# A change to a kernel

A Trainium2 kernel in raw Bass. Each change is traced through the code before it is run; then its result is given, and at the end why.

## The inputs

From the reference program:

~~~python
kernel_name = 'mk_gnn_ffn_d1_gnn_r8_1b92e5'
~~~

The reference program's inputs, by name, type and shape:

~~~text
x: float32 [6250, 256]
src: int32 [100000]
dst: int32 [100000]
edge_attr_64: float32 [100000, 64]
edge_weight: float32 [100000]
L0_gnn_Wq: float32 [256, 256]
L0_gnn_bq: float32 [256]
L0_gnn_Wk: float32 [256, 256]
L0_gnn_bk: float32 [256]
L0_gnn_Wv: float32 [256, 256]
L0_gnn_bv: float32 [256]
L0_gnn_We: float32 [64, 32]
L0_gnn_be: float32 [32]
L0_gnn_Wo: float32 [256, 256]
L0_gnn_bo: float32 [256]
L0_gnn_ln1_g: float32 [256]
L0_gnn_ln1_b: float32 [256]
L0_gnn_ln2_g: float32 [256]
L0_gnn_ln2_b: float32 [256]
L0_gnn_W1: float32 [256, 1024]
L0_gnn_b1: float32 [1024]
L0_gnn_W2: float32 [1024, 256]
L0_gnn_b2: float32 [256]
L0_gnn_alpha: float32 [1]
L0_gnn_beta: float32 [1]
L0_ffn_gamma: float32 [256]
L0_ffn_beta: float32 [256]
L0_ffn_Wr: float32 [256, 8]
L0_ffn_br: float32 [8]
L0_ffn_W1: float32 [8, 256, 512]
L0_ffn_b1: float32 [8, 512]
L0_ffn_W2: float32 [8, 512, 256]
L0_ffn_b2: float32 [8, 256]
~~~

## The kernel

This version passes the check below. Parts that the changes do not touch are left out, as marked.

~~~python
import concourse.bass as bass
from concourse import mybir
from contextlib import ExitStack
P = 128
N, D, H, ED, FF = 6250, 256, 8, 64, 1024
DH = D // H
E = 100000
NE, EH = 8, 512
EPS = 1e-5
TILES = -(-N // P)
LAST = N - (TILES - 1) * P
ROWS = TILES * P
RUN = 784
CH = 8
CHUNKS = RUN // CH
TAIL = E - (P - 1) * RUN
ACC = D + H
BIG = 1e38
PADNODE = 8191
GT = 4
GROUPS = TILES // GT
GC = FF // P
HC = EH // P
A_SPLIT = 112
EC = CH * P
CE = CHUNKS * EC
LASTP = (E - (CHUNKS - 1) * EC) // CH
VC = 4
SR = 64
SE = SR * P
# ... lines 31 to 36 stand in the diff
class Chain:
    def __init__(self, engine, sem):
        self.engine, self.sem, self.base, self.n = engine, sem, 0, 0
    def step(self, instruction):
        instruction.then_inc(self.sem, 1)
        self.n += 1
    def wait(self, hold=False):
        self.engine.wait_ge(self.sem, self.base + self.n)
        if hold:
            self.engine.nop(nofuse=True)
    def link(self, instruction):
        self.step(instruction)
        self.wait()
    def enter(self, i, per_turn):
        self.start = self.base + self.n
        self.base, self.n, self.per = self.start + i * per_turn, 0, per_turn
    def leave(self, turns):
        assert self.n == self.per, (self.n, self.per)
        self.base, self.n = self.start + turns * self.per, 0
def gnn_moe_program(nc, x, src, dst, ef, ew, Wq, bq, Wk, bk, Wv, bv, We, be, Wo, bo, g1, b1n, g2, b2n,
# ... lines 57 to 61 left out
    score_rows = nc.dram_tensor("score_rows", [CE, H], f32)
# ... lines 63 to 65 left out
    exp_rows = nc.dram_tensor("exp_rows", [SLABS * SE, H], f32)
    sum_rows = nc.dram_tensor("sum_rows", [SLABS * SE, ACC], f32)
    ring_rows = nc.dram_tensor("ring_rows", [AHEAD * SE, ACC], f32)
    carry_rows = nc.dram_tensor("carry_rows", [SLABS * P + 1, ACC], f32)
    with ExitStack() as ctx:
        def sb(name, shape, dt=f32):
            return ctx.enter_context(nc.sbuf_tensor(name, shape, dt))
        def sem(name):
            return ctx.enter_context(nc.semaphore(name))
# ... lines 75 to 119 left out
        cut = edges[:, 3 * RUN:4 * RUN + 1]
# ... lines 121 to 146 left out
        end_i = sb("end_i", [P, TILES + GT], i32)
        ring_i = sb("ring_i", [P, TILES + GT], i32)
# ... lines 149 to 156 left out
        SC = RUN * H
        arena = sb("arena", [P, 3 * SC + 4 * CH * D])
        S = arena[:, 0:SC]
        Fm = arena[:, SC:2 * SC]
        Mm = arena[:, 2 * SC:3 * SC]
        o = 3 * SC
        q_ring = [arena[:, o + r * CH * D:o + (r + 1) * CH * D] for r in range(2)]
        k_ring = [arena[:, o + (2 + r) * CH * D:o + (3 + r) * CH * D] for r in range(2)]
        m1_sb = arena[:, SC:SC + NE * 2 * EH].rearrange("p (e k n) -> p e k n", e=NE, k=2)
        m2_sb = arena[:, SC + NE * 2 * EH:SC + NE * (2 * EH + HC * D)].rearrange("p (e c n) -> p e c n", e=NE, c=HC)
        assert NE * (2 * EH + HC * D) <= 2 * SC + 2 * CH * D
        hid = [arena[:, r * HC * 512:(r + 1) * HC * 512].rearrange("p (c n) -> p c n", c=HC) for r in range(2)]
        x3T = arena[:, 2 * HC * 512:2 * HC * 512 + 2 * GT * P].rearrange("p (k n) -> p k n", k=2)
        got = arena[:, 2 * HC * 512 + 2 * GT * P:2 * HC * 512 + 2 * GT * P + GT * ACC].rearrange("p (t n) -> p t n", t=GT)
        assert 2 * HC * 512 + 2 * GT * P + GT * ACC <= SC
        hidg = arena[:, o + 2 * CH * D:o + 4 * CH * D].rearrange("p (c n) -> p c n", c=GC)
        win_hot = [Fm[:, r * EC:(r + 1) * EC] for r in range(2)]
        dst_row = [Fm[:, (2 + r) * EC:(3 + r) * EC].bitcast(i32) for r in range(2)]
        count_junk = qkv[:, 0:2, :].rearrange("p r n -> p (r n)")[:, 0:EC]
        k4_ring = [arena[:, o + r * CH * D:o + (r + 1) * CH * D] for r in range(4)]
        q_win = [Fm[:, 4 * EC + r * D:4 * EC + (r + 1) * D] for r in range(2)]
        assert 4 * EC + 2 * D <= SC
        dst_slab = Fm[:, 2 * RUN:2 * RUN + SLABS * SR].bitcast(i32)
        first_diag = Fm[0:CHUNKS, 2 * RUN + SLABS * SR:2 * RUN + SLABS * SR + CHUNKS]
        src_c = Mm[:, 0:RUN].bitcast(i32)
        zrow = Mm[:, RUN:RUN + D]
        win_all = Mm[:, RUN + D + 512:RUN + D + 512 + 3 * CHUNKS]
        win_node = win_all.rearrange("p (c j) -> p c j", j=3)
        node_split = Mm[:, RUN + D + 512 + 3 * CHUNKS:RUN + D + 512 + 6 * CHUNKS]
        zeros = Mm[:, RUN + D:RUN + D + 512]
        sc_out = [Mm[:, RUN + r * CH * H:RUN + (r + 1) * CH * H] for r in range(2)]
# ... lines 188 to 206 left out
        ps = ctx.enter_context(nc.psum_tensor("ps", [P, 8 * 512], f32))
# ... lines 208 to 212 left out
        dve_steps = sem("dve_steps")
# ... lines 214 to 247 left out
        first_ps = sem("first_ps")
        q_ps = sem("q_ps")
        q_used = sem("q_used")
        score_out = [sem("score_out0"), sem("score_out1")]
        score_in = sem("score_in")
        pad_stored = sem("pad_stored")
        small_ps = sem("small_ps")
        end_ready = sem("end_ready")
        exp_in = sem("exp_in")
        late_ready = sem("late_ready")
# ... lines 258 to 263 stand in the diff
        row_ready = sem("row_ready")
        row_ps = sem("row_ps")
        masks_ready = sem("masks_ready")
        carry_ps = sem("carry_ps")
        carry_ready = sem("carry_ready")
        carry_stored = sem("carry_stored")
        end_idx = sem("end_idx")
        exp_done = sem("exp_done")
        v_in = [sem("v_in0"), sem("v_in1")]
        v_used = sem("v_used")
# ... lines 274 to 276 left out
        got_in = sem("got_in")
# ... lines 278 to 301 left out
        STEP_STEPS = 2 + VC - 1
        SLAB_STEPS = 2 + VS * STEP_STEPS + 2
# ... lines 304 to 308 left out
        def _(sp):
# ... lines 310 to 315 left out
            sp.sem_inc(out_stored, 16)
            for j, w in enumerate((Wq, Wk, Wv)):
                sp.dma_start(wqkv[:, :, j * D:(j + 1) * D], w.rearrange("(c p) n -> p c n", p=P)).then_inc(const_ld, 16)
            for j, b in enumerate((bq, bk, bv)):
# ... lines 320 to 339 left out
            with sp.Fori(0, TURNS1) as g:
# ... lines 341 to 362 left out
            with sp.If(slow > 0):
# ... lines 364 to 367 left out
                with sp.Fori(0, half_tail - 1) as i:
# ... lines 369 to 372 left out
                with sp.Fori(half_tail - 1, CHUNKS // 2 - 1) as i:
# ... lines 374 to 377 left out
            with sp.Else():
                def chunk_in(c, par, np_):
                    w = CH * ED
                    sp.dma_start(efb[0:np_, par, :], ef[bass.ds(c * EC, np_ * CH), :].rearrange("(p r) d -> p (r d)", p=np_)).then_inc(ef_ld[par], 16)
                def dst_in(c, par, n):
                    sp.dma_start(dst_row[par][:, 0:n], dst[bass.ds(c * EC, n)].partition_broadcast(P)).then_inc(dstrow_ld[par], 16)
                def win_in(c, par):
                    first = sp.value_load(dst[bass.ds(c * EC, 1)].rearrange("(o n) -> o n", o=1), min_val=0, max_val=N - 1)
                    sp.dma_start(q_win[par], q_rows[bass.ds(first, P), :]).then_inc(qwin_ld[par], 16)
# ... lines 387 to 390 left out
                sp.dma_start(src_c[:, 0:(CHUNKS - 1) * CH].rearrange("p (c j) -> p c j", j=CH),
                             src[0:(CHUNKS - 1) * EC].rearrange("(c p j) -> p c j", p=P, j=CH)).then_inc(srcc_ld, 16)
                sp.dma_start(src_c[0:LASTP, (CHUNKS - 1) * CH:RUN], src[(CHUNKS - 1) * EC:E].rearrange("(p j) -> p j", j=CH)).then_inc(srcc_ld, 16)
                for par in range(2):
                    chunk_in(par, par, P)
                    dst_in(par, par, EC)
                    win_in(par, par)
                def turn(c, par, np_):
                    sp.wait_ge(efT_ps, c + 1)
                    chunk_in(c + 2, par, np_)
                    sp.wait_ge(hot_ready, c + 1)
                    sp.nop(nofuse=True)
                    dst_in(c + 2, par, np_ * CH)
                    sp.wait_ge(q_ps, 2 * c + 2)
                    sp.nop(nofuse=True)
                    win_in(c + 2, par)
                    scores_go(c, par)
# ... lines 408 to 414 stand in the diff
                turn(CHUNKS - 3, 1, LASTP)
                scores_go(CHUNKS - 2, 0)
# ... lines 417 to 423 stand in the diff
            full, part = SLAB_TAIL // SR, SLAB_TAIL % SR
            last_slab = src[(SLABS - 1) * SE:E]
            sp.dma_start(src_all[0:full, (SLABS - 1) * SR:SLABS * SR], last_slab[0:full * SR].rearrange("(p j) -> p j", j=SR)).then_inc(src_ld, 16)
            sp.dma_start(src_all[full:full + 1, (SLABS - 1) * SR:(SLABS - 1) * SR + part], last_slab[full * SR:SLAB_TAIL].rearrange("(p j) -> p j", p=1)).then_inc(src_ld, 16)
            def exp_slab(n):
                if not (isinstance(n, int) and n == 0):
                    sp.wait_ge(run_ready, n * VS)
                sp.dma_start(ex_slab, exp_rows[bass.ds(n * SE, SE), :].rearrange("(p r) h -> p (r h)", p=P)).then_inc(ex_ld, 16)
            def sums_out(n, k, rows):
                sp.wait_ge(run_ready, n * VS + k + 1)
                rows = rows.rearrange("(p r) a -> p (r a)", p=P)
                sp.dma_start(rows[:, k * (VC * ACC):(k + 1) * (VC * ACC)],
                             sums[:, k % 2, :, :].rearrange("p t a -> p (t a)")).then_inc(run_stored[k % 2], 16)
            def carry_out(n):
                sp.wait_ge(carry_ready, n + 1)
                sp.dma_start(carry_rows[bass.ds(n * P, P), :], carry).then_inc(carry_stored, 16)
            def slab(n, rows):
                exp_slab(n)
                for k in range(VS):
                    sums_out(n, k, rows)
                carry_out(n)
            sp.wait_ge(exp_stored, 16)
            sp.wait_ge(zero_stored, 48)
            sp.wait_ge(late_known, 1)
# ... lines 448 to 457 stand in the diff
                x_tiles(xb, g, nt, xr_ld)
            def rows_out(g, nt):
                sp.wait_ge(y_done, (g + 1) * NE + 1)
                if nt == GT:
                    sp.dma_start(out[bass.ds(g * (GT * P), GT * P), :].rearrange("(t p) d -> p t d", p=P), yo[:, :, :]).then_inc(out_stored, 16)
                else:
                    sp.dma_start(out[(TILES - 1) * P:N, :], yo[0:LAST, 0, :]).then_inc(out_stored, 16)
            def beside(g, r, steps_out, first=False, last=False):
                with sp.If(late_slabs > 0):
                    pass
                with sp.Else():
                    if first:
                        exp_slab(g + AHEAD)
                    for k in steps_out:
# ... lines 472 to 480 stand in the diff
                node_in(g + 2, GT)
                beside(g, r, range(6, VS))
                rows_out(g, GT)
                beside(g, r, (), last=True)
            assert (SLABS - AHEAD) % AHEAD == 1
            with sp.Fori(0, (SLABS - AHEAD) // AHEAD) as i:
                for r in range(AHEAD):
                    turn_beside(AHEAD * i + r, r)
            turn_beside(SLABS - AHEAD - 1, 0)
            for g in range(SLABS - AHEAD, TURNS1):
# ... lines 491 to 497 left out
        def _(pool):
# ... lines 499 to 520 left out
            with pool.Fori(0, GROUPS) as g:
# ... lines 522 to 528 left out
            def gather(dst_t, table, par, j, s):
                pool.indirect_dma_start(dst_t, None, table[:, :], bass.IndirectOffsetOnAxis(ap=gat_i[:, par, j:j + 1], axis=0)).then_inc(s, 16)
            pool.wait_ge(path_known, 1)
            slow = pool.value_load(slow_i[0:1, 0:1], min_val=0, max_val=CHUNKS)
            with pool.If(slow > 0):
                with pool.Fori(0, CHUNKS // 2) as i:
# ... lines 535 to 545 left out
            with pool.Else():
# ... lines 547 to 563 left out
                with pool.Fori(1, CHUNKS // 4) as i:
                    for slot in range(4):
                        k_chunk(4 * i + slot, slot, P)
                k_chunk(CHUNKS - 2, 0, P)
                k_chunk(CHUNKS - 1, 1, LASTP)
                pool.sem_inc(idx_ready, CHUNKS - 1)
            pool.wait_ge(src_ld, 16 * (SLABS + 1))
            pool.nop(nofuse=True)
            def v_rows_in(n, k):
                c, par = n * VS + k, k % 2
                pool.wait_ge(v_used, c + 1)
                pool.nop(nofuse=True)
                pool.tensor_copy(gat_i[:, par, 0:VC], src_all[:, bass.ds(n * SR + k * VC, VC)]).then_inc(idx_ready, 1)
                pool.wait_ge(idx_ready, 2 * CHUNKS + c + 1)
# ... lines 578 to 617 stand in the diff
            def weight_power(g, nt):
                pool.wait_ge(var_ready, n0 + g * 4 + 4)
                nc.gpsimd.tensor_tensor(tv[:, 3, 0:nt], ebase[:, 0:nt], tv[:, 2, 0:nt], ALU.pow).then_inc(rstd_ready, 1)
            def powers(g, nt):
                for j in range(3):
                    norm_power(g, j, nt)
                weight_power(g, nt)
            def sums_used(g):
                pool.wait_ge(attn_ready, g + 1)
                pool.nop(nofuse=True)
            def beside(g, ks):
                with pool.If(late_slabs > 0):
                    pass
                with pool.Else():
# ... lines 632 to 640 stand in the diff
                beside(g, range(8, 14))
                norm_power(g + 1, 1, GT)
                norm_power(g + 1, 2, GT)
                beside(g, range(14, VS))
                weight_power(g + 1, GT)
                sums_used(g + 1)
                ends(g + 2, GT)
            for g in range(SLABS - AHEAD, TURNS1):
                powers(g + 1, GT)
                sums_used(g + 1)
                ends(g + 2, GT if g + 2 < GROUPS else 1)
            powers(GROUPS, 1)
        @block.scalar
        def _(act):
# ... lines 655 to 661 left out
            act.dma_start(dst_slab[:, 0:(SLABS - 1) * SR].rearrange("p (s j) -> p s j", j=SR),
                          dst[0:(SLABS - 1) * SE].rearrange("(s p j) -> p s j", p=P, j=SR)).then_inc(edge_ld, 16)
            last_slab = dst[(SLABS - 1) * SE:E]
            act.dma_start(dst_slab[0:full, (SLABS - 1) * SR:SLABS * SR], last_slab[0:full * SR].rearrange("(p j) -> p j", j=SR)).then_inc(edge_ld, 16)
            act.dma_start(dst_slab[full:full + 1, (SLABS - 1) * SR:(SLABS - 1) * SR + part], last_slab[full * SR:SLAB_TAIL].rearrange("(p j) -> p j", p=1)).then_inc(edge_ld, 16)
            with nc.allow_non_contiguous_dma(reason="the first and last destination of each chunk, once"):
                act.dma_start(span_i[0:CHUNKS, 0:1], dst[0:(CHUNKS - 1) * EC + 1:EC].rearrange("(p o) -> p o", o=1)).then_inc(edge_ld, 16)
                act.dma_start(span_i[0:CHUNKS - 1, 1:2], dst[EC - 1:(CHUNKS - 1) * EC:EC].rearrange("(p o) -> p o", o=1)).then_inc(edge_ld, 16)
            act.dma_start(span_i[CHUNKS - 1:CHUNKS, 1:2], dst[E - 1:E].rearrange("(p o) -> p o", o=1)).then_inc(edge_ld, 16)
            act.dma_start(q_rows[ROWS:ROWS + P, :], zrow[:, :]).then_inc(pad_stored, 16)
            zw = (SLABS * SE - CE) * H // P
            assert zw <= 512
            act.dma_start(exp_rows[CE:SLABS * SE, :].rearrange("(p r) h -> p (r h)", p=P), zeros[:, 0:zw]).then_inc(zero_stored, 16)
# ... lines 675 to 681 left out
            def qkv_group(g, nt):
# ... lines 683 to 685 left out
                for t in range(nt):
                    n = g * GT + t
                    act.wait_ge(qkv_ready, n + 1)
                    for j, rows_t in enumerate((q_rows, k_rows, v_rows)):
                        act.dma_start(rows_t[bass.ds(n * P, P), :], qkv[:, t % 2, j * D:(j + 1) * D]).then_inc(qkv_stored[t % 2], 16)
            with act.Fori(0, GROUPS) as g:
# ... lines 692 to 695 left out
            with act.If(slow > 0):
                with act.Fori(0, CHUNKS // 2) as i:
# ... lines 698 to 701 left out
            with act.Else():
                act.sem_inc(counted, 1)
                def chunk(c, par, n):
                    act.wait_ge(efT_ps, c + 1)
                    nc.scalar.copy(efT[:, par, :], bank(7)).then_inc(efT_ready, 1)
                    act.wait_ge(hot_ready, c + 1)
                    act.wait_ge(counted, c + 1)
                    nc.scalar.activation(count_junk[:, 0:n], win_hot[par][:, 0:n], ACT.Copy, accum_out=node_count[:, par:par + 1]).then_inc(counted, 1)
                with act.Fori(0, CHUNKS // 2 - 1) as i:
                    for par in range(2):
# ... lines 712 to 722 stand in the diff
            count = Chain(act, h_ready)
            def gelus(chunks, nt, first_bias, dest):
                for j in range(chunks):
                    act.wait_ge(h_ps, count.base + count.n + 1)
                    b = count.n % 2
                    count.step(nc.scalar.activation(dest[:, j, 0:nt * P], bank(b)[:, 0:nt * P], ACT.Gelu,
                                                    bias=bias_T[:, first_bias + j:first_bias + j + 1]))
            def copy_T(k, g, nt, dest):
                act.wait_ge(t_ps, 3 * g + k + 1)
                nc.scalar.copy(dest[:, :, 0:nt * P].rearrange("p k (t n) -> p t k n", n=P),
# ... lines 733 to 762 left out
            with act.Fori(0, TURNS1) as g:
                count.enter(g, NE * HC + GC)
                group(g, GT, GT)
            count.leave(TURNS1)
# ... lines 767 to 769 left out
        def _(pe):
            def transposes(src_t, nt, first_bank):
                for t in range(nt):
                    for k in range(2):
                        last = nc.tensor.transpose(ps[:, first_bank * 512 + (2 * t + k) * P:first_bank * 512 + (2 * t + k + 1) * P],
                                                   src_t[:, t, k * P:(k + 1) * P], ident[:, :])
                return last
# ... lines 777 to 780 left out
            def qkv_group(g, nt):
# ... lines 782 to 784 left out
                for t in range(nt):
                    n = g * GT + t
                    if not (isinstance(g, int) and g == 0 and t < 2):
                        pe.wait_ge(qkv_ready, n - 1)
                    o_ = (2 + 2 * (t % 2)) * 512
                    for c0, c1 in ((0, 512), (512, 3 * D)):
                        for k in range(2):
                            last = nc.tensor.matmul(ps[:, o_ + c0:o_ + c1], xT[:, k, t * P:(t + 1) * P], wqkv[:, k, c0:c1],
                                                    start=k == 0, stop=k == 1)
                    last.then_inc(qkv_ps, 1)
            qkv_group(0, GT)
            with pe.Fori(1, GROUPS) as g:
# ... lines 797 to 808 left out
            with pe.If(slow > 0):
                def ef_transposes(c, i, par):
                    pe.wait_ge(ef_ld[par], 48 * (i + 1))
                    for j in range(CH // 2):
                        last = nc.tensor.transpose(bank(par)[:, j * P:(j + 1) * P], efb[:, par, j * P:(j + 1) * P], ident[:, :])
                    last.then_inc(efT_ps, 1)
                def chunk(i, par, ahead, first=False):
# ... lines 816 to 820 left out
                    for j in range(CH // 2):
                        last = nc.tensor.matmul(bank(2 + par)[:, 2 * j * DH:2 * (j + 1) * DH], efT[:, par, j * P:(j + 1) * P], weblk[:, :],
                                                start=True, stop=True)
                    last.then_inc(ep_ready, 1)
                    pe.wait_ge(hits_ready, c + 1)
                    for j in range(CH):
                        last = nc.tensor.matmul(bank(4)[0:TILES, 0:P], hits_hi[:, j, :], hits_lo[:, j, :], start=False,
                                                stop=False, skip_group_check=True)
                    last.then_inc(hits_used, 1)
                ef_transposes(0, 0, 0)
                with pe.Fori(0, CHUNKS // 2 - 1) as i:
# ... lines 832 to 835 left out
            with pe.Else():
                def features_across(c, i, par):
                    pe.wait_ge(ef_ld[par], 16 * (i + 1))
                    for j in range(CH // 2):
                        last = nc.tensor.transpose(bank(7)[:, j * P:(j + 1) * P], efb[:, par, j * P:(j + 1) * P], ident[:, :])
                    last.then_inc(efT_ps, 1)
                def window_chunk(i, par, ahead):
# ... lines 843 to 847 left out
                    for j in range(CH // 2):
                        last = nc.tensor.matmul(bank(5 + par)[:, 2 * j * DH:2 * (j + 1) * DH], efT[:, par, j * P:(j + 1) * P], weblk[:, :], start=True, stop=True)
                    last.then_inc(ep_ready, 1)
                    pe.wait_ge(hot_ready, c + 1)
                    pe.wait_ge(qwin_ld[par], 16 * (i + 1))
                    for half_ in range(2):
                        pe.wait_ge(q_used, 2 * c + half_ + 1)
                        for j in range(CH // 2):
                            t = half_ * (CH // 2) + j
                            last = nc.tensor.matmul(bank(2 * half_, 2)[:, j * D:(j + 1) * D], win_hot[par].rearrange("n (p j) -> n j p", j=CH)[:, t, :],
                                                    q_win[par], start=True, stop=True)
                        last.then_inc(q_ps, 1)
# ... lines 860 to 863 left out
                with pe.Fori(0, CHUNKS // 2 - 1) as i:
# ... lines 865 to 869 left out
            for r in range(2 + 2 * H):
                last = nc.tensor.matmul(ps[:, r * P:(r + 1) * P], ones[:, :], arena[:, 3 * SC + r * P:3 * SC + (r + 1) * P],
                                        start=True, stop=True)
            last.then_inc(small_ps, 1)
# ... lines 874 to 878 left out
            def hidden(chunks, nt, weights, xt):
                for j in range(chunks):
                    if not (isinstance(count.base, int) and count.base + count.n < 2):
                        pe.wait_ge(h_ready, count.base + count.n - 1)
                    b = count.n % 2
                    for k in range(2):
                        last = nc.tensor.matmul(bank(b)[:, 0:nt * P], weights(k, j), xt[:, k, 0:nt * P], start=k == 0, stop=k == 1)
                    count.step(last)
            def first_nodes(n):
                pe.wait_ge(row_ready, n + 1)
                nc.tensor.matmul(bank(7)[:, 0:P], ones[:, :], row_diag, start=True, stop=True).then_inc(row_ps, 1)
            def carries(n):
# ... lines 891 to 893 left out
            def beside(g, product):
                with pe.If(late_slabs > 0):
                    pass
                with pe.Else():
                    product(g + AHEAD)
# ... lines 899 to 901 left out
            def project(g, nt):
                pe.wait_ge(t_ready, 3 * g + 1)
                for t in range(nt):
                    for k in range(2):
                        last = nc.tensor.matmul(bank(4, 2)[:, t * D:(t + 1) * D], xT[:, k, t * P:(t + 1) * P], wo[:, k, :],
                                                start=k == 0, stop=k == 1)
                last.then_inc(o_ps, 1)
# ... lines 909 to 911 left out
            def feed2(g, nt):
                pe.wait_ge(h_ready, count.base + feed_end[0])
                for t in range(nt):
                    for j in range(GC):
                        last = nc.tensor.matmul(bank(4, 2)[:, t * D:(t + 1) * D], hidg[:, j, t * P:(t + 1) * P], w2[:, j, :],
                                                start=j == 0, stop=j == GC - 1)
                last.then_inc(f_ps, 1)
            feed_end = [0]
            def route(g, nt):
                pe.wait_ge(t_ready, 3 * g + 3)
                for t in range(nt):
                    for k in range(2):
                        last = nc.tensor.matmul(bank(6)[:, t * NE:(t + 1) * NE], x3T[:, k, t * P:(t + 1) * P], wr[:, k, :],
                                                start=k == 0, stop=k == 1)
                last.then_inc(r_ps, 1)
            def group(g, nt, ahead, with_slab=False):
# ... lines 928 to 931 left out
                def m2(e):
                    pe.wait_ge(h_ready, count.base + ends_at[e])
                    pe.wait_ge(y_done, g * NE + e + 1)
                    for t in range(nt):
                        for j in range(HC):
                            last = nc.tensor.matmul(bank(2, 2)[:, t * D:(t + 1) * D], hid[e % 2][:, j, t * P:(t + 1) * P],
                                                    m2_sb[:, e, j, :], start=j == 0, stop=j == HC - 1)
                    last.then_inc(y_ps, 1)
                m1(0)
                pe.wait_ge(w_ready, g + 1)
                for t in range(nt):
                    last = nc.tensor.transpose(bank(7)[0:NE, t * P:(t + 1) * P], wmix[:, t, :], ident[:, :])
                last.then_inc(wT_ps, 1)
                m1(1)
                pe.wait_ge(wT_ready, g + 1)
                for t in range(nt):
                    last = nc.tensor.matmul(bank(4, 2)[:, t * D:(t + 1) * D], wT[:, t * P:(t + 1) * P], mb2_sb[:, :], start=True, stop=True)
                last.then_inc(b_ps, 1)
# ... lines 950 to 964 left out
                if with_slab:
                    beside(g, first_nodes)
# ... lines 967 to 971 left out
                if ahead:
                    feed2(g + 1, ahead)
                m1(7)
                m2(6)
                if ahead:
                    T(2, g + 1, ahead, x3_ready, xn)
                m2(7)
                if with_slab:
                    beside(g, carries)
                if ahead:
# ... lines 982 to 1002 stand in the diff
            with pe.Fori(0, SLABS - AHEAD) as g:
                count.enter(g, NE * HC + GC)
                group(g, GT, GT, True)
            count.leave(SLABS - AHEAD)
            for g in range(SLABS - AHEAD, TURNS1):
                group(g, GT, GT)
            group(TURNS1, GT, 1)
            group(GROUPS, 1, 0)
        @block.vector
        def _(dve):
            steps = Chain(dve, dve_steps)
# ... lines 1014 to 1019 left out
            dve.sem_inc(scores_done, 2)
            dve.sem_inc(v_used, 2)
            dve.sem_inc(y_done, 1)
# ... lines 1023 to 1031 left out
            def scale_rows(dst_t, src_t, nt, signal=None):
                for t in range(nt):
                    ins = nc.vector.tensor_scalar(dst_t[:, t, :], src_t[:, t, :], mv[:, t, 0:1], rs[:, t:t + 1], ALU.subtract, ALU.mult)
# ... lines 1035 to 1046 left out
            def group_norms(g, nt):
                dve.wait_ge(x_ld, 16 * (g + 1))
                norm(xb, nt)
                if not (isinstance(g, int) and g == 0):
# ... lines 1051 to 1054 left out
                if not (isinstance(g, int) and g == 0):
# ... lines 1056 to 1058 left out
            def group_qkv(g, nt):
                for t in range(nt):
                    n = g * GT + t
                    dve.wait_ge(qkv_ps, n + 1)
                    if not (isinstance(g, int) and g == 0 and t < 2):
# ... lines 1064 to 1069 left out
            with dve.Fori(1, GROUPS - 1) as g:
                steps.enter(g - 1, 24)
                norms.enter(g - 1, 2)
                group_norms(g + 1, GT)
                group_qkv(g, GT)
            steps.leave(GROUPS - 2)
            norms.leave(GROUPS - 2)
# ... lines 1077 to 1116 left out
            link(nc.vector.tensor_tensor(span[:, 0:1], span[:, 1:2], span[:, 0:1], ALU.subtract))
# ... lines 1118 to 1123 left out
            with dve.If(slow > 0):
                with dve.Fori(0, CHUNKS // 2) as i:
                    steps.enter(i, 6)
                    for par in range(2):
# ... lines 1128 to 1139 left out
                        nc.vector.tensor_reduce(S[:, bass.ds(c * (CH * H), CH * H)], k_ring[par].rearrange("p (a d) -> p a d", d=DH),
                                                AX.X, ALU.add).then_inc(scores_done, 1)
                steps.leave(CHUNKS // 2)
                after_slow = steps.base + steps.n
                if FAST_MORE > 0:
                    dve.sem_inc(dve_steps, FAST_MORE)
            steps.base, steps.n = before_paths
            with dve.Else():
                def hot(c, turn, par):
                    link(nc.vector.tensor_copy(win_c[:, par, :], win_all[:, bass.ds(c * 3, 3)]))
                    dve.wait_ge(dstrow_ld[par], 16 * (turn + 1))
# ... lines 1151 to 1157 left out
                def multiply(c, turn, slot, slot_turn):
# ... lines 1159 to 1166 left out
                    for half_ in range(2):
                        dve.wait_ge(q_ps, 2 * c + half_ + 1)
                        kh = ring[:, half_ * hw:(half_ + 1) * hw]
                        nc.vector.tensor_tensor(kh, kh, bank(2 * half_, 2), ALU.mult).then_inc(q_used, 1)
                    dve.wait_ge(q_used, 2 * c + 4)
                    dve.wait_ge(score_out[par], 16 * (turn + 1))
                    nc.vector.tensor_reduce(sc_out[par], ring.rearrange("p (a d) -> p a d", d=DH), AX.X, ALU.add).then_inc(scores_done, 1)
                dve.sem_inc(q_used, 2)
                for par in range(2):
                    dve.sem_inc(score_out[par], 16)
                hot(0, 0, 0)
                with dve.Fori(0, CHUNKS // 4) as i:
                    steps.enter(i, 12)
                    for slot in range(4):
                        c = 4 * i + slot
                        hot(c + 1, 2 * i + (slot + 1) // 2, (slot + 1) % 2)
                        spread(c, slot % 2)
                        multiply(c, 2 * i + slot // 2, slot, i)
                steps.leave(CHUNKS // 4)
                i_last = CHUNKS // 2 - 1
                hot(CHUNKS - 1, i_last, 1)
                for par in range(2):
                    spread(CHUNKS - 2 + par, par)
                    multiply(CHUNKS - 2 + par, i_last, par, CHUNKS // 4)
# ... lines 1191 to 1197 stand in the diff
            link(nc.vector.tensor_tensor_scan(tots[:, :], ones[0:TILES, :], hist[:, :], 0.0, ALU.mult, ALU.add))
            S3 = S.rearrange("p (t h) -> p t h", h=H)
            F3 = Fm.rearrange("p (t h) -> p t h", h=H)
            M3 = Mm.rearrange("p (t h) -> p t h", h=H)
            dve.wait_ge(scores_done, CHUNKS + 2)
            link(nc.vector.tensor_tensor(S3, S3, ews[:, :].unsqueeze(2).to_broadcast([P, RUN, H]), ALU.mult))
            for h in range(H):
                step(nc.vector.tensor_tensor_scan(F3[:, :, h], cut[:, 0:RUN], S3[:, :, h], -BIG, ALU.add, ALU.max))
            steps.wait()
            for h in range(H):
# ... lines 1208 to 1215 left out
            diag = arena[:, 3 * SC:3 * SC + nr * P]
# ... lines 1217 to 1221 left out
                link(nc.vector.tensor_scalar(pen, ps[:, 0:2 * P].rearrange("p (s n) -> p s n", s=2), small[:, f:f + 1], BIG, ALU.is_equal, ALU.mult))
                link(nc.vector.tensor_scalar(pen, pen, -BIG, None, ALU.add))
                cand = Fm[:, 0:2 * H * P].rearrange("p (s h n) -> p s h n", s=2, h=H)
                link(nc.vector.tensor_tensor(cand, ps[:, 2 * P:nr * P].rearrange("p (s h n) -> p s h n", s=2, h=H),
                                             pen.unsqueeze(2).to_broadcast([P, 2, H, P]), ALU.add))
                link(nc.vector.tensor_reduce(gmax[:, f, :], cand.rearrange("p s h n -> p h s n"), AX.XY, ALU.max))
            for f in range(2):
                mask = Fm[:, f * RUN:(f + 1) * RUN]
                link(nc.vector.tensor_scalar(mask, dstf[:, :], small[:, f:f + 1], BIG, ALU.is_equal, ALU.mult))
                link(nc.vector.tensor_scalar(mask, mask, -BIG, None, ALU.add))
# ... lines 1232 to 1238 stand in the diff
            nc.vector.tensor_scalar(tots[:, :], tots[:, :], small[0:TILES, 0:1], -1.0, ALU.add, ALU.add).then_inc(diag_ready, 1)
            dve.wait_ge(small_ps, 3)
            step(nc.vector.tensor_scalar(end_i[:, 0:TILES], bank(6)[:, 0:TILES], 0.0, None, ALU.max))
            step(nc.vector.tensor_scalar(has[:, 0:TILES], bank(6)[:, P:P + TILES], 0.0, None, ALU.is_gt))
            step(nc.vector.memset(late[:, :], 0.0))
            steps.wait()
            for g in range(SLABS - 2):
                step(nc.vector.tensor_scalar(late[:, g * GT:(g + 1) * GT], bank(6)[:, g * GT:(g + 1) * GT], float((g + 2) * SE), None, ALU.is_ge))
            steps.wait()
            for g in range(2, GROUPS + 1):
                t0, t1 = g * GT, min((g + 1) * GT, TILES)
                step(nc.vector.scalar_tensor_tensor(late[:, t0:t1], bank(6)[:, t0:t1], float((g - 1) * SE), late[:, t0:t1], ALU.is_lt, ALU.add))
            number = [sums[:, 0, 0, j * TILES:(j + 1) * TILES] for j in range(3)]
            step(nc.vector.tensor_scalar(number[2].bitcast(i32), end_i[:, 0:TILES], 6, None, ALU.arith_shift_right))
            assert SR == 1 << 6
            ringf = sums[:, 0, 1, 0:TILES]
            link(nc.vector.tensor_copy(ringf, end_i[:, 0:TILES]))
            turn_ = sums[:, 0, 2, 0:TILES]
            step(nc.vector.tensor_scalar(turn_, ringf, float(AHEAD * SE), None, ALU.is_ge))
            for m in range(2, -(-E // (AHEAD * SE))):
                steps.wait()
                step(nc.vector.scalar_tensor_tensor(turn_, ringf, float(m * AHEAD * SE), turn_, ALU.is_ge, ALU.add))
            steps.wait()
            nc.vector.scalar_tensor_tensor(ring_i[:, 0:TILES], turn_, -float(AHEAD * SE), ringf, ALU.mult, ALU.add).then_inc(end_ready, 1)
# ... lines 1263 to 1267 left out
            link(nc.vector.tensor_tensor(number[1], bank(6)[:, 0:TILES], hist_T[:, :], ALU.subtract))
# ... lines 1269 to 1273 left out
            for par in range(2):
                dve.sem_inc(run_stored[par], 16)
# ... lines 1276 to 1278 left out
            def run_step(n, k):
                c, par = n * VS + k, k % 2
                new = sums[:, par, :, :]
                step(nc.vector.tensor_copy(keep_c[:, :], keep_all[:, bass.ds(n * SR + k * VC, VC)]))
                dve.wait_ge(run_stored[par], 16 * (n * (VS // 2) + k // 2 + 1))
# ... lines 1284 to 1287 left out
                dve.wait_ge(v_in[par], 16 * VC * (n * (VS // 2) + k // 2 + 1))
# ... lines 1289 to 1310 left out
            def carry_take(n):
                dve.wait_ge(carry_ps, n + 1)
                if not (isinstance(n, int) and n == 0):
                    dve.wait_ge(carry_stored, 16 * n)
                nc.vector.tensor_copy(carry, bank(7)[:, P:P + ACC]).then_inc(carry_ready, 1)
                dve.wait_ge(carry_ready, n + 1)
                link(nc.vector.scalar_tensor_tensor(totals[:, :], carry, same[:, 0:1], sums[:, 1, VC - 1, :], ALU.mult, ALU.add))
            def slab(n):
                carry_rows_ask(n)
                for k in range(VS):
                    run_step(n, k)
# ... lines 1322 to 1340 stand in the diff
                step(nc.vector.tensor_copy(has_c[:, 0:nt], has[:, bass.ds(g * GT, nt)]))
                steps.wait()
                dve.wait_ge(got_in, (g * GT + nt) * 32)
                link(nc.vector.tensor_tensor(got[:, 0:nt, :], got[:, 0:nt, :], got_carry[:, 0:nt, :], ALU.add))
                link(nc.vector.reciprocal(rec[:, 0:nt, :], got[:, 0:nt, D:ACC]))
                link(nc.vector.tensor_tensor(rec[:, 0:nt, :], rec[:, 0:nt, :], has_c[:, 0:nt].unsqueeze(2).to_broadcast([P, nt, H]), ALU.mult))
                for t in range(nt):
                    ins = nc.vector.tensor_tensor(attn[:, t, :].rearrange("p (h d) -> p h d", h=H), got[:, t, 0:D].rearrange("p (h d) -> p h d", h=H),
                                                  rec[:, t, :].unsqueeze(2).to_broadcast([P, H, DH]), ALU.mult)
                    if t < nt - 1:
# ... lines 1351 to 1374 left out
            def D4(g, nt):
# ... lines 1376 to 1391 left out
                norms.step(nc.vector.tensor_tensor(df, m2_, m1_, ALU.subtract))
# ... lines 1393 to 1400 left out
            def beside(g, ks, ask=False, masks=False, take=False):
                before = steps.n
                dve.nop(nofuse=True)
                with dve.If(late_slabs > 0):
                    dve.sem_inc(dve_steps, len(ks) * STEP_STEPS + 2 * ask + masks + take)
                with dve.Else():
                    if ask:
                        carry_rows_ask(g + AHEAD)
                    for k in ks:
                        run_step(g + AHEAD, k)
                    if masks:
                        carry_masks(g + AHEAD)
                    if take:
                        carry_take(g + AHEAD)
# ... lines 1415 to 1423 stand in the diff
                    dve.wait_ge(y_ps, g * NE + e + 1)
                    dest = yo if e == NE - 1 else y
                    base = x2 if e == 0 else y
                    if e == NE - 1:
                        dve.wait_ge(out_stored, 16 * g + 16)
                    for t in range(nt):
                        ins = nc.vector.scalar_tensor_tensor(dest[:, t, :], bank(2, 2)[:, t * D:(t + 1) * D], wmix[:, t, e:e + 1],
                                                             base[:, t, :], ALU.mult, ALU.add)
                        if t < nt - 1:
                            step(ins)
# ... lines 1434 to 1439 left out
                if with_slab:
                    beside(g, (0, 1))
# ... lines 1442 to 1444 left out
                if with_slab:
                    beside(g, (2, 3))
                add(1)
                if with_slab:
                    beside(g, (4, 5))
# ... lines 1450 to 1452 left out
                if with_slab:
                    beside(g, (6, 7), ask=True)
                add(3)
                if with_slab:
                    beside(g, (8, 9))
                add(4)
                if with_slab:
                    beside(g, (10, 11))
                add(5)
                if with_slab:
                    beside(g, (12, 13))
# ... lines 1464 to 1466 left out
                if with_slab:
                    beside(g, (14, 15), masks=True)
                add(7)
                if with_slab:
                    beside(g, (), take=True)
# ... lines 1472 to 1474 left out
            with dve.Fori(0, SLABS - AHEAD) as g:
                steps.enter(g, 176)
                norms.enter(g, 4)
                group(g, GT, GT, True)
            steps.leave(SLABS - AHEAD)
            norms.leave(SLABS - AHEAD)
# ... lines 1481 to 1502 left out
~~~

## The check

Each version is built for the chip and then run in the instruction-level simulator with its race detector on. The run must end, and the outputs must be finite and agree with the reference within bounds. A version can fail by a data race, a semaphore race, a deadlock, NaN or inf, wrong values, a read of memory that it has not written, or a refusal by the build. The simulator fills memory that was never written with NaN and refuses most reads of bytes that still belong to an earlier tile.

## Change 1, to the kernel above

~~~diff
--- before.py
+++ after.py
@@ -31,6 +31,7 @@
 SLABS = -(-E // SE)
 VS = SR // VC
 AHEAD = 3
+FIRST = 2
 SLAB_TAIL = E - (SLABS - 1) * SE
 assert VS % 2 == 0 and SLABS - AHEAD < GROUPS
 assert LASTP * CH == E - (CHUNKS - 1) * EC and CE == P * RUN
@@ -258,6 +259,7 @@
         late_ps = sem("late_ps")
         late_known = sem("late_known")
         exp_stored = sem("exp_stored")
+        exp_rest = sem("exp_rest")
         zero_stored = sem("zero_stored")
         src_ld = sem("src_ld")
         ex_ld = sem("ex_ld")
@@ -408,7 +410,16 @@
                 def scores_go(c, par):
                     sp.wait_ge(scores_done, c + 3)
                     sp.dma_start(score_rows[bass.ds(c * EC, EC), :].rearrange("(p j) h -> p (j h)", p=P), sc_out[par]).then_inc(score_out[par], 16)
-                with sp.Fori(0, CHUNKS // 2 - 2) as i:
+                EARLY = CHUNKS // 2 - 8
+                p1 = 2 * EARLY * EC // RUN
+                runs = score_rows[:, :].rearrange("(p r) h -> p (r h)", p=P)
+                with sp.Fori(0, EARLY) as i:
+                    for par in range(2):
+                        turn(2 * i + par, par, P)
+                for par in range(2):
+                    sp.wait_ge(score_out[par], 16 * (EARLY + 1))
+                sp.dma_start(S[0:p1, :], runs[0:p1, :]).then_inc(score_in, 16)
+                with sp.Fori(EARLY, CHUNKS // 2 - 2) as i:
                     for par in range(2):
                         turn(2 * i + par, par, P)
                 turn(CHUNKS - 4, 0, P)
@@ -417,7 +428,7 @@
                 scores_go(CHUNKS - 1, 1)
                 for par in range(2):
                     sp.wait_ge(score_out[par], 16 * (CHUNKS // 2 + 1))
-                sp.dma_start(S, score_rows[:, :].rearrange("(p r) h -> p (r h)", p=P)).then_inc(score_in, 16)
+                sp.dma_start(S[p1:P, :], runs[p1:P, :]).then_inc(score_in, 16)
             sp.wait_ge(scores_done, CHUNKS + 2)
             for j in range(SLABS - 1):
                 sp.dma_start(src_all[:, j * SR:(j + 1) * SR], src[j * SE:(j + 1) * SE].rearrange("(p j) -> p j", p=P)).then_inc(src_ld, 16)
@@ -448,10 +459,11 @@
             late_slabs = sp.value_load(late_i[0:1, 0:1], min_val=0, max_val=P)
             with sp.If(late_slabs > 0):
                 slab(0, sum_rows[0:SE, :])
+                sp.wait_ge(exp_rest, 16)
                 with sp.Fori(1, SLABS) as n:
                     slab(n, sum_rows[bass.ds(n * SE, SE), :])
             with sp.Else():
-                for n in range(AHEAD):
+                for n in range(FIRST):
                     slab(n, ring_rows[n * SE:(n + 1) * SE, :])
             def node_in(g, nt):
                 sp.dma_start(h0[:, 0:nt, :], h0_rows[bass.ds(g * (GT * P), nt * P), :].rearrange("(t p) d -> p t d", p=P)).then_inc(h0_ld, 16)
@@ -472,9 +484,12 @@
                         sums_out(g + AHEAD, k, ring_rows[r * SE:(r + 1) * SE, :])
                     if last:
                         carry_out(g + AHEAD)
+            sp.wait_ge(exp_rest, 16)
             node_in(0, GT)
+            beside(-1, AHEAD - 1, range(0, 8), first=True)
             sp.wait_ge(x1_ready, 1)
             node_in(1, GT)
+            beside(-1, AHEAD - 1, range(8, VS), last=True)
             def turn_beside(g, r):
                 beside(g, r, range(0, 6), first=True)
                 sp.wait_ge(x1_ready, g + 2)
@@ -578,40 +593,41 @@
                 pool.nop(nofuse=True)
                 for j in range(VC):
                     gather(v_ring[:, par, j * D:(j + 1) * D], v_rows, par, j, v_in[par])
-            with pool.Fori(0, AHEAD) as n:
+            with pool.Fori(0, FIRST) as n:
                 for k in range(VS):
                     v_rows_in(n, k)
             pool.wait_ge(late_known, 1)
             late_slabs = pool.value_load(late_i[0:1, 0:1], min_val=0, max_val=P)
             with pool.If(late_slabs > 0):
-                with pool.Fori(AHEAD, SLABS) as n:
+                with pool.Fori(FIRST, SLABS) as n:
                     for k in range(VS):
                         v_rows_in(n, k)
                 for par in range(2):
                     pool.wait_ge(run_stored[par], 16 * (SLABS * VS // 2 + 1))
                 pool.wait_ge(carry_stored, 16 * SLABS)
             pool.wait_ge(end_ready, 2)
+            pool.wait_ge(exp_rest, 16)
             pool.wait_ge(zero_stored, 48)
             def ends(g, nt):
-                done = min(max(g + 2, AHEAD), SLABS) if isinstance(g, int) else g + 2
+                done = min(g + 2, SLABS) if isinstance(g, int) else g + 2
                 for par in range(2):
                     pool.wait_ge(run_stored[par], 16 * (done * (VS // 2) + 1))
                 pool.wait_ge(carry_stored, 16 * done)
                 pool.nop(nofuse=True)
-                def rows_of(ends_i, table):
+                def rows_of(ends_i, table, rows):
                     pool.tensor_copy(end_c[:, 0:nt], ends_i[:, bass.ds(g * GT, nt)]).then_inc(end_idx, 1)
                     pool.tensor_copy(end_c[:, GT:GT + nt], carry_i[:, bass.ds(g * GT, nt)]).then_inc(end_idx, 1)
                     pool.wait_ge(end_idx, 2 * g + 2)
                     pool.nop(nofuse=True)
                     for t in range(nt):
-                        pool.indirect_dma_start(got[:, t, :], None, table[:, :],
+                        pool.indirect_dma_start(got[:, t, :], None, table[0:rows, :],
                                                 bass.IndirectOffsetOnAxis(ap=end_c[:, t:t + 1], axis=0)).then_inc(got_in, 16)
                         pool.indirect_dma_start(got_carry[:, t, :], None, carry_rows[:, :],
                                                 bass.IndirectOffsetOnAxis(ap=end_c[:, GT + t:GT + t + 1], axis=0)).then_inc(got_in, 16)
                 with pool.If(late_slabs > 0):
-                    rows_of(end_i, sum_rows)
+                    rows_of(end_i, sum_rows, SLABS * SE)
                 with pool.Else():
-                    rows_of(ring_i, ring_rows)
+                    rows_of(ring_i, ring_rows, (FIRST if isinstance(g, int) and g == 0 else AHEAD) * SE)
             n0 = 2 * (GROUPS + 1)
             def norm_power(g, j, nt):
                 rstd(n0 + g * 4 + j, nt)
@@ -632,9 +648,14 @@
                     for k in ks:
                         v_rows_in(g + AHEAD, k)
             ends(0, GT)
+            beside(-1, range(0, 10))
+            norm_power(0, 0, GT)
+            beside(-1, range(10, VS))
+            norm_power(0, 1, GT)
+            norm_power(0, 2, GT)
+            weight_power(0, GT)
             sums_used(0)
             ends(1, GT)
-            powers(0, GT)
             with pool.Fori(0, SLABS - AHEAD) as g:
                 beside(g, range(0, 8))
                 norm_power(g + 1, 0, GT)
@@ -712,11 +733,16 @@
                         chunk(2 * i + par, par, EC)
                 chunk(CHUNKS - 2, 0, EC)
                 chunk(CHUNKS - 1, 1, LASTP * CH)
-            act.wait_ge(exp_in, 1)
-            nc.scalar.activation(S, S, ACT.Exp).then_inc(exp_done, 1)
-            act.wait_ge(exp_done, 1)
-            act.dma_start(exp_rows[0:CE, :].rearrange("(p r) h -> p (r h)", p=P), S).then_inc(exp_stored, 16)
+            for half_, (c0, c1) in enumerate(((0, SC // 2), (SC // 2, SC))):
+                act.wait_ge(exp_in, half_ + 1)
+                nc.scalar.activation(S[:, c0:c1], S[:, c0:c1], ACT.Exp).then_inc(exp_done, 1)
+            act.wait_ge(exp_done, 2)
+            p1 = -(-FIRST * SE // RUN)
+            v = exp_rows[0:CE, :].rearrange("(p r) h -> p (r h)", p=P)
+            act.dma_start(v[0:p1, :], S[0:p1, :]).then_inc(exp_stored, 16)
+            act.dma_start(v[p1:P, :], S[p1:P, :]).then_inc(exp_rest, 16)
             act.wait_ge(exp_stored, 16)
+            act.wait_ge(exp_rest, 16)
             for e in range(NE):
                 act.dma_start(m1_sb[:, e, :, :], M1[e, :, :].rearrange("(k p) n -> p k n", p=P)).then_inc(w_ld, 16)
                 act.dma_start(m2_sb[:, e, :, :], M2[e, :, :].rearrange("(c p) n -> p c n", p=P)).then_inc(w_ld, 16)
@@ -982,21 +1008,23 @@
                     route(g + 1, ahead)
             pe.wait_ge(late_ready, 1)
             nc.tensor.matmul(bank(7)[0:1, 0:1], late_max[:, :], ones[:, 0:1], start=True, stop=True).then_inc(late_ps, 1)
-            with pe.Fori(0, AHEAD) as n:
+            with pe.Fori(0, FIRST) as n:
                 first_nodes(n)
                 carries(n)
             pe.wait_ge(late_known, 1)
             late_slabs = pe.value_load(late_i[0:1, 0:1], min_val=0, max_val=P)
             with pe.If(late_slabs > 0):
-                with pe.Fori(AHEAD, SLABS) as n:
+                with pe.Fori(FIRST, SLABS) as n:
                     first_nodes(n)
                     carries(n)
             T(0, 0, GT, attn_ready, attn)
             project(0, GT)
             T(1, 0, GT, x1_ready, xn)
+            beside(-1, first_nodes)
             feed(0, GT)
             feed_end[0] = count.n
             feed2(0, GT)
+            beside(-1, carries)
             T(2, 0, GT, x3_ready, xn)
             route(0, GT)
             pe.wait_ge(w_ld, 16 * 2 * NE)
@@ -1191,7 +1219,7 @@
                 if fast_less > 0:
                     dve.sem_inc(dve_steps, fast_less)
                     steps.n += fast_less
-                dve.wait_ge(score_in, 16)
+                dve.wait_ge(score_in, 32)
             assert steps.base + steps.n == after_slow + FAST_MORE, (steps.base + steps.n - after_slow)
             dve.wait_ge(hits_used, CHUNKS + 1)
             link(nc.vector.tensor_copy(hist[:, :], bank(4)[0:TILES, 0:P]))
@@ -1232,7 +1260,8 @@
                 for h in range(H):
                     step(nc.vector.scalar_tensor_tensor(M3[:, :, h], mask, gmax[:, f, h:h + 1], M3[:, :, h], ALU.add, ALU.max))
                 steps.wait()
-            nc.vector.tensor_tensor(S, S, Mm, ALU.subtract).then_inc(exp_in, 1)
+            for c0, c1 in ((0, SC // 2), (SC // 2, SC)):
+                nc.vector.tensor_tensor(S[:, c0:c1], S[:, c0:c1], Mm[:, c0:c1], ALU.subtract).then_inc(exp_in, 1)
             dve.wait_ge(small_ps, 2)
             step(nc.vector.tensor_copy(small[0:TILES, 0:1], bank(5)[0:TILES, 0:1]))
             steps.wait()
@@ -1322,19 +1351,19 @@
                 carry_masks(n)
                 carry_take(n)
             slab(0)
-            with dve.Fori(1, AHEAD) as n:
+            with dve.Fori(1, FIRST) as n:
                 steps.enter(n - 1, SLAB_STEPS)
                 slab(n)
-            steps.leave(AHEAD - 1)
+            steps.leave(FIRST - 1)
             late_slabs = dve.value_load(late_i[0:1, 0:1], min_val=0, max_val=P)
             before_paths = (steps.base, steps.n)
             with dve.If(late_slabs > 0):
-                with dve.Fori(AHEAD, SLABS) as n:
-                    steps.enter(n - AHEAD, SLAB_STEPS)
+                with dve.Fori(FIRST, SLABS) as n:
+                    steps.enter(n - FIRST, SLAB_STEPS)
                     slab(n)
-                steps.leave(SLABS - AHEAD)
+                steps.leave(SLABS - FIRST)
             with dve.Else():
-                dve.sem_inc(dve_steps, (SLABS - AHEAD) * SLAB_STEPS)
+                dve.sem_inc(dve_steps, (SLABS - FIRST) * SLAB_STEPS)
             def bc(t_, nt):
                 return t_.unsqueeze(1).to_broadcast([P, nt, D])
             def D1(g, nt):
@@ -1415,9 +1444,13 @@
                     dve.nop(nofuse=True)
                 assert steps.n - before == len(ks) * STEP_STEPS + 2 * ask + masks + take
             def prepare_first(nt):
+                beside(-1, (0, 1, 2, 3))
                 D1(0, nt)
+                beside(-1, (4, 5, 6, 7), ask=True)
                 D2(0, nt)
+                beside(-1, range(8, VS), masks=True)
                 D3(0, nt)
+                beside(-1, (), take=True)
                 D4(0, nt)
             def group(g, nt, ahead, with_slab=False):
                 def add(e):
~~~

### Trace

**Step 1. The hunks.**
- Constants: `FIRST = 2`. With the printed numbers, SE = 8192, SLABS = 13, VS = 16, RUN = 784, CHUNKS = 98, SC = 6272.
- Semaphore `exp_rest` added.
- SP, fast path: the score loop is split at EARLY; `score_rows` is read into S by two DMAs on `score_in`.
- SP, slabs: two slabs before the groups, slab 2 through `beside(-1, ...)`, plus `exp_rest` waits.
- Pool: FIRST in the loops, `done` in `ends`, `table[0:rows]`, norms of group 0 interleaved with the gathers of slab 2.
- ACT: exp in two column halves; two stores, on `exp_stored` and `exp_rest`.
- PE: FIRST loops; `first_nodes` and `carries` of slab 2 placed inside group 0's prologue (bank 7).
- DVE: `score_in` 32, split subtract, FIRST loops and step totals, `prepare_first` with `beside`.

**Step 2. The early score load.** EARLY = 49 - 8 = 41. The first loop runs turns 0 to 81, which store edges 0 to 83967. p1 = 83968 // 784 = 107, and 107 × 784 = 83888, so rows 0 to 106 are wholly stored. Is completion awaited? `score_out[par]` starts at 16 from DVE, and 41 stores per parity give 16 × 42, the value of `16 * (EARLY + 1)`. No later store has been issued by SP then, so no other increment can fill the count. The second loop runs i = 41 to 46, turns 82 to 93, then 94, 95 and the two last scores. The second DMA fills partitions 107 to 127; all 128 are covered.

**Step 3. Is S free that early?** In the fast path the printed views put `win_hot`, `dst_row` and `q_win` in Fm, `src_c` and `sc_out` in Mm, and `k4_ring` from offset o. None lies in S. The slow path's writes of S are in the other branch. DVE waits `score_in` for 32, both DMAs, before using S. Lines 188 to 206 are left out, so another alias there cannot be examined.

**Step 4. Exp halves.** DVE subtracts columns 0 to 3135 and then 3136 to 6271, one `exp_in` each. ACT waits 1, then 2. The first activation touches columns that the second subtract does not. `act.wait_ge(exp_done, 2)` precedes both stores. Unseen waits on `exp_done` or `exp_in` are possible; no printed one remains at the old count.

**Step 5. Exp stores.** `-(-FIRST * SE // RUN)` parses as -((-16384) // 784) = 21. 21 × 784 = 16464, which covers the 16384 rows of slabs 0 and 1. SP waits `exp_stored` before those. Slab 2 and later: the late branch has `sp.wait_ge(exp_rest, 16)` before its loop, where slab 1 is already safe; the other path waits it before `beside(-1, ...)`. Could S be overwritten while the second store reads it? `got` lies in S, and Pool waits `exp_rest` before `ends(0)`. The weight loads into Fm and Mm, and the ACT writes of `hid` and `x3T`, come after ACT's own waits on both stores.

**Step 6. Semaphores of slab 2.** `ends(0)` waits `run_stored` 16 × 17 = 272. Could a slab 2 store supply part of that? `run_step(2, 0)` first waits 16 × (2 × 8 + 0 + 1) = 272 on parity 0, and step 1 the same on parity 1. The 17th store per parity exists only after the first 16 landed. `carry_take(2)` waits `carry_stored` 32, so `carry_out(2)` cannot fill the wait for 32 in `ends(0)`.

**Step 7. DRAM races around ends(0).** Slab 2 stores to `ring_rows[2*SE:3*SE]` may be issued before `D1(0)` has waited `got_in`, since DVE does steps 0 to 3 before `D1(0)`. The gather takes `table[0:2*SE]`, so the regions are disjoint. Are the indices below 16384? `late` marks group 0 ends at or above `float((g + 2) * SE)` = 16384, and a nonzero count takes the other branch. `carry_rows` is passed whole to the gathers of `ends(0)`, but `carry_out(2)` follows `carry_take(2)`, which DVE reaches after `D1(0)` has waited `got_in`. That closes the pair by completion.

**Step 8. ends(1) and slab 3.** `ends(1)` reads all three slots after `done` = 3: `run_stored` 400 and `carry_stored` 48. Slab 3 overwrites slot 0 in group 0's loop trip. The trips with g at least 1 have the same shape, `ends(g+1)` issued at the end of the previous trip, and the loop body is untouched.

**Step 9. Pool against DVE, deadlock.** A gather of step c waits `v_used` c + 1 from a start of 2, so Pool may lead by two steps. Pool's range(0, 10) needs DVE through step 7. DVE does 0 to 3, `D1(0)` (needs `ends(0)`, already issued), 4 to 7, then `D2(0)`. Pool then reaches `norm_power(0, 0)`. Might D2 need norm 1 as well? In the loop Pool issues norm 1 only after gathers 0 to 13, needing DVE through step 11; DVE's bodies are left out, but D2 producing `x1_ready` fits SP's wait between steps 5 and 6. Pool's 10 to 15 need DVE through 13; DVE runs 8 to 15 before `D3(0)`. Norms 1, 2 and the weight follow with no gather left. No cycle.

**Step 10. SP in that cycle.** `node_in(0)`, `exp_slab(2)` after `run_ready` 32, stores 0 to 7, then `x1_ready` 1. DVE delivers steps 0 to 7 before D2. Steps 8 and 9 need stores 6 and 7, issued before that wait. The last stores and `carry_out(2)` need only steps 8 to 15 and the take. `ends(1)` gets its 48, and nothing in D3 or D4 waits on it.

**Step 11. PE.** `first_nodes(2)` needs the ask, done before D2, while PE stands at `T(1, ..., x1_ready)`; satisfied. DVE's masks need `row_ps`, sent before `feed(0)`. `carries` needs the masks, made before D3; `f_ps` for D3 is sent by `feed2` ahead of `carries`. The take comes after D3 and before D4. Bank 7: the row product, then carries after masks, then `wT` after `w_ready`, which follows D4. T's banks are left out; in the loop T(2) also falls between the row product and the carries, which argues against bank 7.

**Step 12. DVE counts.** SLAB_STEPS = 2 + 16 × 5 + 2 = 84. Both arms add 11 × 84. The besides have 4 steps, 4 plus ask, 8 plus masks, and take: 80 + 2 + 1 + 1 = 84, and the skipping arm adds the same formula. `len(range(8, VS))` is legal. `Fori(1, FIRST)` has one trip, `leave(1)` agrees.

**Step 13. Weighing.** No fault was found. The riskiest new access is slab 2's ring store beside the gather of `ends(0)`; the gather's indices stay below 16384, so the rows are disjoint. What remains open is in left-out lines: D2's norms, T's banks, S aliases, other `exp_done` waiters. The forecast is that the version passes.

Verdict before the run: it passes the check (chance of passing: 80 in 100).

### Result

The version passed the check.

## Why change 1 passed

A near version failed with a data race:

~~~text
RaceCondition: Single-core race (core 0)
WRITE(arena) without proper synchronization with prior op READ(arena) that updates exp_rest to 16, but this WRITE only waited on exp_rest >= 0. Both are SDMA packets (numbered per (queue, engine) ring, over the whole run, in the order their producers registered them): prior is packets on HWDGE queue of Activation (qActDynamicHW) engines 0 (#169 on engine 0); current is packets on SWDGE queue 0 (qPoolDynamic) engines 0,1,2,3,4,5,6,7,8,9,10,11,12,13,14,15 (#912 on engine 0): different DMA queues, and nothing but a waited semaphore orders packets across queues. Remedy: wait the earlier DMA's sema [cut]
[cut]
~~~

From that version to this one:

~~~diff
--- before.py
+++ after.py
@@ -607,4 +607,5 @@
                 pool.wait_ge(carry_stored, 16 * SLABS)
             pool.wait_ge(end_ready, 2)
+            pool.wait_ge(exp_rest, 16)
             pool.wait_ge(zero_stored, 48)
             def ends(g, nt):
~~~

Change 1 splits the exp store. `act.dma_start(v[p1:P, :], S[p1:P, :]).then_inc(exp_rest, 16)` reads S from partition 21 up, and, where `late_slabs` is 0, SP starts slabs 0 and 1 after `exp_stored` with no wait on `exp_rest`. Pool's first gather in `ends(0)` writes `got`, which starts at arena column 5120 and ends at 6176, inside the 6272 columns of S.

On that path, the `run_stored` and `carry_stored` waits of Pool's `ends(0)` reach back only to `exp_stored`. SP's and ACT's own `exp_rest` waits do not hold Pool. The line that does is `pool.wait_ge(exp_rest, 16)`, placed before `ends(0)`.

The near version differs only by that line. Its message names a WRITE(arena) on the Pool queue that "only waited on exp_rest >= 0" against a READ(arena) on the Activation queue that updates `exp_rest` to 16. The write is very likely the `got` gather, since the message names only the arena.

Before the change, SP waited `exp_stored` for the store of all of S ahead of the slabs, so `run_stored` carried that order to Pool.

The rule is in the message ("nothing but a waited semaphore orders packets across queues"), and the Trainium skill's DMA page agrees: across queues, wait for the full completion semaphore of the earlier DMA before issuing the later one. On the chip the near version could store overwritten exp values; not run there.

The trace in hindsight. Step 5 decided it: "`got` lies in S, and Pool waits `exp_rest` before `ends(0)`" is the pair in the near version's message. Recounted: 107 and 21 partitions, `score_out` 672, `run_stored` 272 and 400, 84 steps a slab. Step 13 picked the ring store beside `ends(0)` as riskiest; the near version failed at the access of step 5. Step 8 leaned on the unchanged loop shape, and steps 3, 4, 9 and 11 on left-out lines (S aliases, `exp_done` waiters, D2's norms, T's banks). The pass settles these doubts for the simulator's run on the path that its inputs took; the other branches remain not run as far as is shown.

To carry over. When one DMA store is split over two semaphores so that consumers may start after the first part, list every later write into the source buffer, gathers from another queue included, and check that each waits for the second part too.
